# First raw-Bass version of the DLRM tower: table gathers, three interaction layers on a ring of product slots with split FP32R and plain FP32 matmuls, and the top MLP

A Trainium2 kernel in raw Bass, reviewed for correctness before it was run.

## The reference

~~~python
import numpy as np
import jax
import jax.numpy as jnp
def _softmax(x, axis=-1):
    return jax.nn.softmax(x, axis=axis)
def _gelu(x):
    return jax.nn.gelu(x, approximate=True)
def _silu(x):
    return jax.nn.silu(x)
def _sigmoid(x):
    return jax.nn.sigmoid(x)
def _layernorm(x, axis=-1, eps=1e-05):
    m = jnp.mean(x, axis=axis, keepdims=True)
    v = jnp.var(x, axis=axis, keepdims=True)
    return (x - m) / jnp.sqrt(v + eps)
def _scatter_add(tgt, idx, src, axis=0):
    return tgt.at[idx].add(src)
def _segment_sum(src, seg, n):
    return jax.ops.segment_sum(src, seg, n)
kernel_name = 'mk_dlrm_tower_d1_rec_r8_1eb9c9'
def setup_inputs(seed: int=0):
    np.random.seed(seed)
    _w = jnp.asarray
    def _rec_inputs():
        import jax
        import jax.numpy as jnp
        _tk = jax.random.key(seed)
        dense_ctx = jax.random.normal(jax.random.fold_in(_tk, 190), (1024, 16), jnp.float32)
        ids = jnp.stack([jax.random.randint(jax.random.fold_in(_tk, 200 + f), (1024,), 0, v, jnp.int32) for f, v in enumerate([125000, 1000, 1000, 125000, 1000, 125000, 12500, 1250, 1250, 125000, 1000, 1000, 12500, 12500, 12500, 1000, 1250, 125000, 1000, 1000, 125000, 1000, 125000, 1000, 125000, 125000, 12500, 1000, 1000, 125000, 1000, 12500, 1250, 12500, 125000, 12500, 12500, 125000, 125000])], axis=1)
        tbl_0 = 0.05 * jax.random.normal(jax.random.fold_in(_tk, 500 + 0), (125000, 16), jnp.float32)
        tbl_1 = 0.05 * jax.random.normal(jax.random.fold_in(_tk, 500 + 1), (1000, 16), jnp.float32)
        tbl_2 = 0.05 * jax.random.normal(jax.random.fold_in(_tk, 500 + 2), (1000, 16), jnp.float32)
        tbl_3 = 0.05 * jax.random.normal(jax.random.fold_in(_tk, 500 + 3), (125000, 16), jnp.float32)
        tbl_4 = 0.05 * jax.random.normal(jax.random.fold_in(_tk, 500 + 4), (1000, 16), jnp.float32)
        tbl_5 = 0.05 * jax.random.normal(jax.random.fold_in(_tk, 500 + 5), (125000, 16), jnp.float32)
        tbl_6 = 0.05 * jax.random.normal(jax.random.fold_in(_tk, 500 + 6), (12500, 16), jnp.float32)
        tbl_7 = 0.05 * jax.random.normal(jax.random.fold_in(_tk, 500 + 7), (1250, 16), jnp.float32)
        tbl_8 = 0.05 * jax.random.normal(jax.random.fold_in(_tk, 500 + 8), (1250, 16), jnp.float32)
        tbl_9 = 0.05 * jax.random.normal(jax.random.fold_in(_tk, 500 + 9), (125000, 16), jnp.float32)
        tbl_10 = 0.05 * jax.random.normal(jax.random.fold_in(_tk, 500 + 10), (1000, 16), jnp.float32)
        tbl_11 = 0.05 * jax.random.normal(jax.random.fold_in(_tk, 500 + 11), (1000, 16), jnp.float32)
        tbl_12 = 0.05 * jax.random.normal(jax.random.fold_in(_tk, 500 + 12), (12500, 16), jnp.float32)
        tbl_13 = 0.05 * jax.random.normal(jax.random.fold_in(_tk, 500 + 13), (12500, 16), jnp.float32)
        tbl_14 = 0.05 * jax.random.normal(jax.random.fold_in(_tk, 500 + 14), (12500, 16), jnp.float32)
        tbl_15 = 0.05 * jax.random.normal(jax.random.fold_in(_tk, 500 + 15), (1000, 16), jnp.float32)
        tbl_16 = 0.05 * jax.random.normal(jax.random.fold_in(_tk, 500 + 16), (1250, 16), jnp.float32)
        tbl_17 = 0.05 * jax.random.normal(jax.random.fold_in(_tk, 500 + 17), (125000, 16), jnp.float32)
        tbl_18 = 0.05 * jax.random.normal(jax.random.fold_in(_tk, 500 + 18), (1000, 16), jnp.float32)
        tbl_19 = 0.05 * jax.random.normal(jax.random.fold_in(_tk, 500 + 19), (1000, 16), jnp.float32)
        tbl_20 = 0.05 * jax.random.normal(jax.random.fold_in(_tk, 500 + 20), (125000, 16), jnp.float32)
        tbl_21 = 0.05 * jax.random.normal(jax.random.fold_in(_tk, 500 + 21), (1000, 16), jnp.float32)
        tbl_22 = 0.05 * jax.random.normal(jax.random.fold_in(_tk, 500 + 22), (125000, 16), jnp.float32)
        tbl_23 = 0.05 * jax.random.normal(jax.random.fold_in(_tk, 500 + 23), (1000, 16), jnp.float32)
        tbl_24 = 0.05 * jax.random.normal(jax.random.fold_in(_tk, 500 + 24), (125000, 16), jnp.float32)
        tbl_25 = 0.05 * jax.random.normal(jax.random.fold_in(_tk, 500 + 25), (125000, 16), jnp.float32)
        tbl_26 = 0.05 * jax.random.normal(jax.random.fold_in(_tk, 500 + 26), (12500, 16), jnp.float32)
        tbl_27 = 0.05 * jax.random.normal(jax.random.fold_in(_tk, 500 + 27), (1000, 16), jnp.float32)
        tbl_28 = 0.05 * jax.random.normal(jax.random.fold_in(_tk, 500 + 28), (1000, 16), jnp.float32)
        tbl_29 = 0.05 * jax.random.normal(jax.random.fold_in(_tk, 500 + 29), (125000, 16), jnp.float32)
        tbl_30 = 0.05 * jax.random.normal(jax.random.fold_in(_tk, 500 + 30), (1000, 16), jnp.float32)
        tbl_31 = 0.05 * jax.random.normal(jax.random.fold_in(_tk, 500 + 31), (12500, 16), jnp.float32)
        tbl_32 = 0.05 * jax.random.normal(jax.random.fold_in(_tk, 500 + 32), (1250, 16), jnp.float32)
        tbl_33 = 0.05 * jax.random.normal(jax.random.fold_in(_tk, 500 + 33), (12500, 16), jnp.float32)
        tbl_34 = 0.05 * jax.random.normal(jax.random.fold_in(_tk, 500 + 34), (125000, 16), jnp.float32)
        tbl_35 = 0.05 * jax.random.normal(jax.random.fold_in(_tk, 500 + 35), (12500, 16), jnp.float32)
        tbl_36 = 0.05 * jax.random.normal(jax.random.fold_in(_tk, 500 + 36), (12500, 16), jnp.float32)
        tbl_37 = 0.05 * jax.random.normal(jax.random.fold_in(_tk, 500 + 37), (125000, 16), jnp.float32)
        tbl_38 = 0.05 * jax.random.normal(jax.random.fold_in(_tk, 500 + 38), (125000, 16), jnp.float32)
        _rk = jax.random.fold_in(_tk, 7)
        W_top1 = 0.0606339 * jax.random.normal(jax.random.fold_in(_tk, 801), (272, 512), jnp.float32)
        W_top2 = 0.0441942 * jax.random.normal(jax.random.fold_in(_tk, 802), (512, 256), jnp.float32)
        W_top3 = 0.0625 * jax.random.normal(jax.random.fold_in(_tk, 803), (256, 1), jnp.float32)
        b_top1 = jnp.zeros((512,), jnp.float32)
        b_top2 = jnp.zeros((256,), jnp.float32)
        return (dense_ctx, ids, tbl_0, tbl_1, tbl_2, tbl_3, tbl_4, tbl_5, tbl_6, tbl_7, tbl_8, tbl_9, tbl_10, tbl_11, tbl_12, tbl_13, tbl_14, tbl_15, tbl_16, tbl_17, tbl_18, tbl_19, tbl_20, tbl_21, tbl_22, tbl_23, tbl_24, tbl_25, tbl_26, tbl_27, tbl_28, tbl_29, tbl_30, tbl_31, tbl_32, tbl_33, tbl_34, tbl_35, tbl_36, tbl_37, tbl_38, W_top1, b_top1, W_top2, b_top2, W_top3)
    dense_ctx, ids, tbl_0, tbl_1, tbl_2, tbl_3, tbl_4, tbl_5, tbl_6, tbl_7, tbl_8, tbl_9, tbl_10, tbl_11, tbl_12, tbl_13, tbl_14, tbl_15, tbl_16, tbl_17, tbl_18, tbl_19, tbl_20, tbl_21, tbl_22, tbl_23, tbl_24, tbl_25, tbl_26, tbl_27, tbl_28, tbl_29, tbl_30, tbl_31, tbl_32, tbl_33, tbl_34, tbl_35, tbl_36, tbl_37, tbl_38, W_top1, b_top1, W_top2, b_top2, W_top3 = _rec_inputs()
    def _L0_rec_setup():
        import jax, jax.numpy as jnp
        import numpy as np
        B, F0, D = (256, 39, 16)
        LAYER_SIZES = [128, 128, 128]
        key = jax.random.key(seed)
        ks = jax.random.split(key, 1 + 2 * len(LAYER_SIZES))
        inputs = jax.random.normal(ks[0], (B, F0, D), dtype=jnp.float32)
        out = {'inputs': inputs}
        field_nums = [F0]
        for i, size in enumerate(LAYER_SIZES):
            fk = field_nums[-1]
            fan_in = F0 * fk
            scale = np.sqrt(2.0 / (fan_in + size)).astype(np.float32)
            out[f'w{i}'] = jax.random.normal(ks[1 + 2 * i], (F0, fk, size), dtype=jnp.float32) * scale
            out[f'b{i}'] = jnp.zeros((size,), dtype=jnp.float32)
            field_nums.append(size // 2)
        return out
    _L0_rec_all = _L0_rec_setup()
    _L0_rec_in = {k: v for k, v in _L0_rec_all.items() if k in ('w0', 'w1', 'w2', 'b0', 'b1', 'b2')}
    del _L0_rec_all
    return {'dense_ctx': dense_ctx, 'ids': ids, 'tbl_0': tbl_0, 'tbl_1': tbl_1, 'tbl_2': tbl_2, 'tbl_3': tbl_3, 'tbl_4': tbl_4, 'tbl_5': tbl_5, 'tbl_6': tbl_6, 'tbl_7': tbl_7, 'tbl_8': tbl_8, 'tbl_9': tbl_9, 'tbl_10': tbl_10, 'tbl_11': tbl_11, 'tbl_12': tbl_12, 'tbl_13': tbl_13, 'tbl_14': tbl_14, 'tbl_15': tbl_15, 'tbl_16': tbl_16, 'tbl_17': tbl_17, 'tbl_18': tbl_18, 'tbl_19': tbl_19, 'tbl_20': tbl_20, 'tbl_21': tbl_21, 'tbl_22': tbl_22, 'tbl_23': tbl_23, 'tbl_24': tbl_24, 'tbl_25': tbl_25, 'tbl_26': tbl_26, 'tbl_27': tbl_27, 'tbl_28': tbl_28, 'tbl_29': tbl_29, 'tbl_30': tbl_30, 'tbl_31': tbl_31, 'tbl_32': tbl_32, 'tbl_33': tbl_33, 'tbl_34': tbl_34, 'tbl_35': tbl_35, 'tbl_36': tbl_36, 'tbl_37': tbl_37, 'tbl_38': tbl_38, 'W_top1': W_top1, 'b_top1': b_top1, 'W_top2': W_top2, 'b_top2': b_top2, 'W_top3': W_top3, 'L0_rec_w0': _L0_rec_in['w0'], 'L0_rec_w1': _L0_rec_in['w1'], 'L0_rec_w2': _L0_rec_in['w2'], 'L0_rec_b0': _L0_rec_in['b0'], 'L0_rec_b1': _L0_rec_in['b1'], 'L0_rec_b2': _L0_rec_in['b2']}
def reference(dense_ctx, ids, tbl_0, tbl_1, tbl_2, tbl_3, tbl_4, tbl_5, tbl_6, tbl_7, tbl_8, tbl_9, tbl_10, tbl_11, tbl_12, tbl_13, tbl_14, tbl_15, tbl_16, tbl_17, tbl_18, tbl_19, tbl_20, tbl_21, tbl_22, tbl_23, tbl_24, tbl_25, tbl_26, tbl_27, tbl_28, tbl_29, tbl_30, tbl_31, tbl_32, tbl_33, tbl_34, tbl_35, tbl_36, tbl_37, tbl_38, W_top1, b_top1, W_top2, b_top2, W_top3, L0_rec_w0, L0_rec_w1, L0_rec_w2, L0_rec_b0, L0_rec_b1, L0_rec_b2):
    import jax
    import jax.numpy as jnp
    def _L0_rec_ref(inputs, w0, w1, w2, b0, b1, b2):
        import jax, jax.numpy as jnp
        import numpy as np
        B, F0, D = (256, 39, 16)
        LAYER_SIZES = [128, 128, 128]
        x0 = inputs
        xk = inputs
        params = [(w0, b0), (w1, b1), (w2, b2)]
        n_layers = len(params)
        direct = []
        for idx, (W, b) in enumerate(params):
            z = jnp.einsum('bhd,bkd,hks->bsd', x0, xk, W) + b[None, :, None]
            z = jax.nn.relu(z)
            if idx != n_layers - 1:
                half = z.shape[1] // 2
                xk = z[:, :half, :]
                direct.append(z[:, half:, :])
            else:
                direct.append(z)
        logit = jnp.sum(jnp.concatenate(direct, axis=1), axis=-1)
        return logit
    e = jnp.stack([tbl_0[ids[:, 0]], tbl_1[ids[:, 1]], tbl_2[ids[:, 2]], tbl_3[ids[:, 3]], tbl_4[ids[:, 4]], tbl_5[ids[:, 5]], tbl_6[ids[:, 6]], tbl_7[ids[:, 7]], tbl_8[ids[:, 8]], tbl_9[ids[:, 9]], tbl_10[ids[:, 10]], tbl_11[ids[:, 11]], tbl_12[ids[:, 12]], tbl_13[ids[:, 13]], tbl_14[ids[:, 14]], tbl_15[ids[:, 15]], tbl_16[ids[:, 16]], tbl_17[ids[:, 17]], tbl_18[ids[:, 18]], tbl_19[ids[:, 19]], tbl_20[ids[:, 20]], tbl_21[ids[:, 21]], tbl_22[ids[:, 22]], tbl_23[ids[:, 23]], tbl_24[ids[:, 24]], tbl_25[ids[:, 25]], tbl_26[ids[:, 26]], tbl_27[ids[:, 27]], tbl_28[ids[:, 28]], tbl_29[ids[:, 29]], tbl_30[ids[:, 30]], tbl_31[ids[:, 31]], tbl_32[ids[:, 32]], tbl_33[ids[:, 33]], tbl_34[ids[:, 34]], tbl_35[ids[:, 35]], tbl_36[ids[:, 36]], tbl_37[ids[:, 37]], tbl_38[ids[:, 38]]], axis=1)
    z = _L0_rec_ref(e, L0_rec_w0, L0_rec_w1, L0_rec_w2, L0_rec_b0, L0_rec_b1, L0_rec_b2)
    z = z.reshape(z.shape[0], -1)
    h = jnp.concatenate([z, dense_ctx], axis=1)
    h = jnp.maximum(h @ W_top1 + b_top1, 0.0)
    h = jnp.maximum(h @ W_top2 + b_top2, 0.0)
    y = h @ W_top3
    return y
_drawn_inputs = setup_inputs
def setup_inputs(seed=0):
    import zlib
    import numpy as np
    out = dict(_drawn_inputs(seed))
    spreads = {'b_top1': (0.0, 2.0),
     'b_top2': (0.0, 2.0),
     'L0_rec_b0': (0.0, 0.353),
     'L0_rec_b1': (0.0, 0.532),
     'L0_rec_b2': (0.0, 0.8)}
    factors = {'tbl_0': 8.0,
     'tbl_1': 8.0,
     'tbl_2': 8.0,
     'tbl_3': 8.0,
     'tbl_4': 8.0,
     'tbl_5': 8.0,
     'tbl_6': 8.0,
     'tbl_7': 8.0,
     'tbl_8': 8.0,
     'tbl_9': 8.0,
     'tbl_10': 8.0,
     'tbl_11': 8.0,
     'tbl_12': 8.0,
     'tbl_13': 8.0,
     'tbl_14': 8.0,
     'tbl_15': 8.0,
     'tbl_16': 8.0,
     'tbl_17': 8.0,
     'tbl_18': 8.0,
     'tbl_19': 8.0,
     'tbl_20': 8.0,
     'tbl_21': 8.0,
     'tbl_22': 8.0,
     'tbl_23': 8.0,
     'tbl_24': 8.0,
     'tbl_25': 8.0,
     'tbl_26': 8.0,
     'tbl_27': 8.0,
     'tbl_28': 8.0,
     'tbl_29': 8.0,
     'tbl_30': 8.0,
     'tbl_31': 8.0,
     'tbl_32': 8.0,
     'tbl_33': 8.0,
     'tbl_34': 8.0,
     'tbl_35': 8.0,
     'tbl_36': 8.0,
     'tbl_37': 8.0,
     'tbl_38': 8.0,
     'L0_rec_w0': 8.0,
     'L0_rec_w1': 6.25,
     'L0_rec_w2': 4.829,
     'dense_ctx': 8.0}
    for name, (base, spread) in spreads.items():
        noise = np.random.default_rng([zlib.crc32(name.encode()), seed]).standard_normal(out[name].shape)
        drawn = base * np.exp(spread * noise) if base else spread * noise
        out[name] = jnp.asarray(drawn.astype(out[name].dtype))
    for name, factor in factors.items():
        out[name] = (out[name] * factor).astype(out[name].dtype)
    return out
~~~

## The kernel

A first version; none has passed the check yet.

The kernel gathers 39 embedding tables in chunks of 128 rows, transposes them, stores them to DRAM scratch and reloads them as shifted and paired copies. VectorE forms the field products, and TensorE contracts them with the layer weights. To shorten PE time, some product groups are split into an FP32R high part rounded by ScalarE and a low part subtracted by VectorE, and the rest stay in FP32. Layers of neighbouring steps are interleaved as 0, 2, 1 after a prologue that runs layers 0 and 1 of step 0, so that every engine has independent work; the MLP then reuses the pair buffers.

~~~python
import concourse.bass as bass
from concourse import mybir
FP32 = mybir.dt.float32
FP32R = mybir.dt.float32r
I32 = mybir.dt.int32
ALU = mybir.AluOpType
ACT = mybir.ActivationFunctionType
AX = mybir.AxisListType
B, F, D, S = 1024, 39, 16, 128
HALF = S // 2
CHUNK = 128
CHUNKS = B // CHUNK
QS = 4
SB = CHUNK // QS
N = SB * D
STEPS = CHUNKS * QS
SHIFTS = (F + 1) // 2
SLOTS = S // F
ROWS0 = SLOTS * F
TILES0 = -(-SHIFTS // SLOTS)
LAST0 = (SHIFTS - SLOTS * (TILES0 - 1)) * F
TILES = (F + 1) // 2
LASTT = (F - 2 * (TILES - 1)) * HALF
GT = 4
GROUPS = {0: [(0, 4), (4, TILES0)], 1: [(a, a + GT) for a in range(0, TILES, GT)]}
GROUPS[2] = GROUPS[1]
SPLIT = {0: (0, 1), 1: (0, 1, 2), 2: (2,)}
G_FIRST = len(GROUPS[0]) + len(GROUPS[1])
G_STEP = G_FIRST + len(GROUPS[2])
K_FIRST = len(SPLIT[0]) + len(SPLIT[1])
K_STEP = K_FIRST + len(SPLIT[2])
RING = 4
HRING = 2
J1, J2, DENSE = 512, 256, 16
MN = 512
def rows_of(layer, tile):
    if layer == 0:
        return LAST0 if tile == TILES0 - 1 else ROWS0
    return LASTT if tile == TILES - 1 else S
def tile_at(layer, t, split):
    at = 0
    for l in range(3):
        for g, (a, b) in enumerate(GROUPS[l]):
            if (g in SPLIT[l]) == split:
                if l == layer and a <= t < b:
                    return at + t - a
                at += b - a
    return at
def build(nc, dense, ids, tables, wa, wb, w1, w2, biases, wt1, bt1, wt2, bt2, wt3, ident, out):
    def sb(name, shape, dt=FP32):
        return nc.alloc_sbuf_tensor(name, shape, dt)
    sem = nc.alloc_semaphore
    x0_dram = nc.dram_tensor("x0_scratch", [STEPS, 2 * F, N], FP32).ap()
    ids_all = sb("ids_all", [CHUNK, CHUNKS, F], I32)
    ids_now = sb("ids_now", [CHUNK, F], I32)
    emb = sb("emb", [CHUNK, F * D])
    x0t = sb("x0t", [F, QS, D, SB])
    eye = sb("eye", [128, 128])
    x0_rep = sb("x0_rep", [ROWS0, N])
    x0_shift = sb("x0_shift", [ROWS0, TILES0, N])
    x0_pair = sb("x0_pair", [S, 2, TILES, N])
    x_dup = {1: sb("x1_dup", [S, N]), 2: sb("x2_dup", [S, N])}
    direct01 = sb("direct01", [S, N])
    direct2 = sb("direct2", [S, N])
    logit01 = sb("logit01", [S, B])
    logit2 = sb("logit2", [S, B])
    prod_ptr = nc.sbuf_base
    prod = sb("prod", [S, RING, GT, N])
    low = nc.alloc_sbuf_tensor_at("low", [S, RING, GT, N], FP32R, offset=prod_ptr)
    high = sb("high", [S, HRING, GT, N], FP32R)
    n32, nsp = tile_at(3, 0, False), tile_at(3, 0, True)
    w_32 = sb("w_32", [S, n32, S])
    w_hi = sb("w_hi", [S, nsp, S], FP32R)
    w_lo = sb("w_lo", [S, nsp, S], FP32R)
    bias = sb("bias", [S, 3])
    bias_t1 = sb("bias_t1", [128, J1 // 128])
    bias_t2 = sb("bias_t2", [128, J2 // 128])
    w_t3 = sb("w_t3", [128, J2 // 128])
    stage = prod[:, :, :, :].rearrange("p r g n -> p (r g n)").rearrange("p (t s) -> p t s", s=S)
    STAGE = {0: 0, 1: 2 * TILES0, 2: 2 * TILES0 + TILES}
    even = x0_pair[:, 0, :, :].rearrange("p t n -> p (t n)")
    odd = x0_pair[:, 1, :, :].rearrange("p t n -> p (t n)")
    w_t1 = even[:, 0:3 * J1].rearrange("p (k j) -> p k j", k=3)
    w_t2 = even[:, 3 * J1:3 * J1 + 4 * J2].rearrange("p (k j) -> p k j", k=4)
    dense_t = even[0:DENSE, 3 * J1 + 4 * J2:3 * J1 + 4 * J2 + B]
    y_row = even[0:1, 3 * J1 + 4 * J2 + B:3 * J1 + 4 * J2 + 2 * B]
    dense_in = even[:, 3 * J1 + 4 * J2 + 2 * B:3 * J1 + 4 * J2 + 2 * B + CHUNKS * DENSE].rearrange(
        "p (c f) -> p c f", f=DENSE)
    h1 = odd[:, 0:4 * B].rearrange("p (m b) -> p m b", m=4)
    h2 = odd[:, 4 * B:6 * B].rearrange("p (m b) -> p m b", m=2)
    z_ps = {l: nc.alloc_psum_tensor(f"z{l}_ps", [S, N], FP32) for l in range(3)}
    tr_ps = [nc.alloc_psum_tensor(f"tr{i}_ps", [S, N], FP32) for i in range(2)]
    MR = 3
    mlp_ps = [nc.alloc_psum_tensor(f"mlp{i}_ps", [128, MN], FP32) for i in range(MR)]
    s_ids, s_idsc, s_eye, s_dense = sem("ids_loaded"), sem("ids_copied"), sem("eye_loaded"), sem("dense_loaded")
    s_w, s_bias, s_wz = sem("weights_loaded"), sem("biases_loaded"), sem("weights_zeroed")
    s_xz = sem("x0_pads_zeroed")
    s_ws, s_wp = sem("weights_summed"), sem("weights_ready")
    s_emb = sem("emb_gathered")
    s_tr, s_trc, s_scr = sem("transposed"), sem("transposes_copied"), sem("x0_stored")
    s_shift, s_pair = sem("shifts_loaded"), [sem("pairs_loaded_even"), sem("pairs_loaded_odd")]
    s_prod, s_used = sem("products_ready"), sem("products_used")
    s_hi, s_lo = sem("high_ready"), sem("low_ready")
    s_z = {l: sem(f"z{l}_ready") for l in range(3)}
    s_x = {1: sem("x1_ready"), 2: sem("x2_ready")}
    s_d = {l: sem(f"direct{l}_ready") for l in range(3)}
    s_sum01, s_sum2 = sem("direct01_summed"), sem("direct2_summed")
    s_wt = sem("mlp_weights_loaded")
    s_dtr, s_dtc = sem("dense_transposed"), sem("dense_copied")
    s_m, s_mr = sem("mlp_product_ready"), sem("mlp_relu_done")
    s_out = sem("y_stored")
    def layers_of(c, q):
        if c is None:
            return (0, 1)
        return (2,) if q == QS - 1 and isinstance(c, int) and c == CHUNKS - 1 else (0, 2, 1)
    def start_of(c, q, layer):
        g, k = (0, 0) if c is None else (G_FIRST + G_STEP * q + G_STEP * QS * c, K_FIRST + K_STEP * q + K_STEP * QS * c)
        for l in layers_of(c, q):
            if l == layer:
                return g, k
            g, k = g + len(GROUPS[l]), k + len(SPLIT[l])
    def step_of(c, q, layer):
        return 0 if c is None else QS * c + (q + (0 if layer == 2 else 1))
    def slot_of(c, q, layer):
        last = isinstance(c, int) and c == CHUNKS - 1 and layers_of(c, q) == (2,)
        if c is None or last:
            return start_of(c, q, layer)
        return start_of(0, q, layer)
    block = nc.Block()
    with block:
        @block.sync
        def _(sp):
            sp.dma_start(ids_all[:, :, :], ids.rearrange("(c p) f -> p c f", p=CHUNK)).then_inc(s_ids, 16)
            sp.dma_start(eye[:, :], ident).then_inc(s_eye, 16)
            sp.wait_ge(s_wz, 1)
            full = ROWS0 * (TILES0 - 1)
            sp.dma_start(stage[0:ROWS0, 0:TILES0 - 1, :],
                         wa[0:full, :].rearrange("(t p) s -> p t s", p=ROWS0)).then_inc(s_w, 16)
            sp.dma_start(stage[0:LAST0, TILES0 - 1, :], wa[full:full + LAST0, :]).then_inc(s_w, 16)
            sp.dma_start(stage[F:ROWS0, TILES0, :], wb[F:ROWS0, :]).then_inc(s_w, 16)
            sp.dma_start(stage[0:ROWS0, TILES0 + 1:2 * TILES0 - 1, :],
                         wb[ROWS0:full, :].rearrange("(t p) s -> p t s", p=ROWS0)).then_inc(s_w, 16)
            sp.dma_start(stage[0:LAST0, 2 * TILES0 - 1, :], wb[full:full + LAST0, :]).then_inc(s_w, 16)
            for l, w in ((1, w1), (2, w2)):
                flat = w.rearrange("h k s -> (h k) s")
                n = S * (TILES - 1)
                sp.dma_start(stage[:, STAGE[l]:STAGE[l] + TILES - 1, :],
                             flat[0:n, :].rearrange("(t p) s -> p t s", p=S)).then_inc(s_w, 16)
                sp.dma_start(stage[0:LASTT, STAGE[l] + TILES - 1, :], flat[n:n + LASTT, :]).then_inc(s_w, 16)
            def row(i, r):
                return x0_dram[i, r, :]
            def load_shifts(i):
                for j in range(SLOTS):
                    tiles = len(range(j, SHIFTS, SLOTS))
                    at = row(i, j)
                    sp.dma_start(x0_shift[j * F:(j + 1) * F, 0:tiles, :],
                                 bass.AP(at.tensor, at.offset, [[N, F], [SLOTS * N, tiles], [1, N]])).then_inc(s_shift, 16)
                    sp.dma_start(x0_rep[j * F:(j + 1) * F, :], x0_dram[i, 0:F, :]).then_inc(s_shift, 16)
            def load_pairs(i, parity):
                for j in range(2):
                    tiles = len(range(j, F, 2))
                    at = row(i, j)
                    sp.dma_start(x0_pair[j * HALF:(j + 1) * HALF, parity, 0:tiles, :],
                                 bass.AP(at.tensor, at.offset, [[0, HALF], [2 * N, tiles], [1, N]])).then_inc(s_pair[parity], 16)
            def chunk(c):
                sp.wait_ge(s_scr, 32 * (c + 1))
                for q in range(QS):
                    i = QS * c + q
                    if not (isinstance(c, int) and i == 0):
                        if isinstance(c, int) and i == 1:
                            sp.wait_ge(s_prod, len(GROUPS[0]))
                        else:
                            sp.wait_ge(s_prod, G_STEP * i + (G_FIRST - 2 * G_STEP + len(GROUPS[0])))
                    load_shifts(i)
                    if not (isinstance(c, int) and i < 2):
                        sp.wait_ge(s_prod, G_STEP * i + (G_FIRST - 2 * G_STEP + len(GROUPS[0]) + len(GROUPS[2])))
                    load_pairs(i, q % 2)
            sp.wait_ge(s_xz, 1)
            chunk(0)
            with sp.Fori(1, CHUNKS) as c:
                chunk(c)
            sp.wait_ge(s_prod, start_of(CHUNKS - 1, QS - 2, 1)[0])
            sp.dma_start(dense_in, dense.rearrange("(c p) f -> p c f", p=CHUNK)).then_inc(s_dense, 16)
            sp.dma_start(w_t1[:, 0:2, :], wt1[0:2 * S, :].rearrange("(k p) j -> p k j", p=S)).then_inc(s_wt, 16)
            sp.dma_start(w_t1[0:DENSE, 2, :], wt1[2 * S:2 * S + DENSE, :]).then_inc(s_wt, 16)
            sp.dma_start(w_t2, wt2.rearrange("(k p) j -> p k j", p=128)).then_inc(s_wt, 16)
            sp.wait_ge(s_mr, 2 * 4 + 2 * 2 + 2)
            sp.dma_start(out.rearrange("b o -> o b"), y_row[:, :]).then_inc(s_out, 16)
            sp.wait_ge(s_out, 16)
        @block.gpsimd
        def _(pool):
            pool.wait_ge(s_ids, 16)
            def gather(c):
                nc.gpsimd.tensor_copy(ids_now[:, :], ids_all[:, c, :]).then_inc(s_idsc, 1)
                pool.wait_ge(s_idsc, c + 1)
                for f in range(F):
                    pool.indirect_dma_start(emb[:, f * D:(f + 1) * D], None, tables[f][:, :],
                                            bass.IndirectOffsetOnAxis(ap=ids_now[:, f:f + 1], axis=0)).then_inc(s_emb, 16)
            def store(c):
                pool.wait_ge(s_trc, QS * (c + 1))
                for half in range(2):
                    dst = x0_dram[bass.ds(QS * c, QS), half * F:(half + 1) * F, :]
                    pool.dma_start(dst.rearrange("q f n -> f q n"),
                                   x0t[:, :, :, :].rearrange("f q d b -> f q (d b)")).then_inc(s_scr, 16)
            gather(0)
            store(0)
            with pool.Fori(1, CHUNKS) as c:
                pool.wait_ge(s_tr, QS * c)
                pool.wait_ge(s_emb, 16 * F * c)
                gather(c)
                store(c)
        @block.tensor
        def _(pe):
            def transposes(c):
                pe.wait_ge(s_emb, 16 * F * (c + 1))
                rows = emb[:, :].rearrange("b (f d) -> b d f", d=D)
                for r in range(4):
                    if not (isinstance(c, int) and c == 0 and r < 2):
                        pe.wait_ge(s_trc, 4 * c + r - 1)
                    for d in range(4):
                        last = nc.tensor.transpose(tr_ps[r % 2][0:F, d * CHUNK:(d + 1) * CHUNK],
                                                   rows[:, 4 * r + d, :], eye[:, :])
                    last.then_inc(s_tr, 1)
            def layer(l, c, q, step):
                g0, k0 = start_of(c, q, l)
                sg, sk = slot_of(c, q, l)
                if not (isinstance(step, int) and step == 0):
                    pe.wait_ge(s_d[l], step)
                k = 0
                last_tile = GROUPS[l][-1][1] - 1
                for g, (a, b) in enumerate(GROUPS[l]):
                    slot = (sg + g) % RING
                    if g in SPLIT[l]:
                        hslot = (sk + k) % HRING
                        pe.wait_ge(s_hi, k0 + k + 1)
                        for t in range(a, b):
                            n, at = rows_of(l, t), tile_at(l, t, True)
                            p = high[0:n, hslot, t - a, :]
                            nc.tensor.matmul(z_ps[l][:, :], w_hi[0:n, at, :], p, start=(t == 0), stop=False)
                            nc.tensor.matmul(z_ps[l][:, :], w_lo[0:n, at, :], p, start=False, stop=False)
                        pe.wait_ge(s_lo, k0 + k + 1)
                        for t in range(a, b):
                            n, at = rows_of(l, t), tile_at(l, t, True)
                            last = nc.tensor.matmul(z_ps[l][:, :], w_hi[0:n, at, :], low[0:n, slot, t - a, :],
                                                    start=False, stop=(t == last_tile))
                        k += 1
                    else:
                        pe.wait_ge(s_prod, g0 + g + 1)
                        for t in range(a, b):
                            n, at = rows_of(l, t), tile_at(l, t, False)
                            last = nc.tensor.matmul(z_ps[l][:, :], w_32[0:n, at, :], prod[0:n, slot, t - a, :],
                                                    start=(t == 0), stop=(t == last_tile))
                    last.then_inc(s_used, 1)
            pe.wait_ge(s_eye, 16)
            transposes(0)
            pe.wait_ge(s_wp, 1)
            layer(0, None, 0, 0)
            layer(1, None, 0, 0)
            def body(c, q):
                if q == 1 and not (isinstance(c, int) and c == CHUNKS - 1):
                    transposes(c + 1)
                for l in layers_of(c, q):
                    layer(l, c, q, step_of(c, q, l))
            with pe.Fori(0, CHUNKS - 1) as c:
                for q in range(QS):
                    body(c, q)
            for q in range(QS):
                body(CHUNKS - 1, q)
            pe.wait_ge(s_dense, 16)
            for r in range(2):
                for j in range(4):
                    last = nc.tensor.transpose(tr_ps[r][0:DENSE, j * CHUNK:(j + 1) * CHUNK],
                                               dense_in[:, 4 * r + j, :], eye[:, :])
                last.then_inc(s_dtr, 1)
            pe.wait_ge(s_wt, 48)
            pe.wait_ge(s_dtc, 2)
            pe.wait_ge(s_sum01, STEPS)
            pe.wait_ge(s_sum2, STEPS)
            n = 0
            for nb in range(B // MN):
                cols = slice(nb * MN, (nb + 1) * MN)
                for m in range(J1 // 128):
                    if n >= MR:
                        pe.wait_ge(s_mr, n - MR + 1)
                    ps = mlp_ps[n % MR]
                    js = slice(m * 128, (m + 1) * 128)
                    nc.tensor.matmul(ps[:, :], w_t1[:, 0, js], logit01[:, cols], start=True, stop=False)
                    nc.tensor.matmul(ps[:, :], w_t1[:, 1, js], logit2[:, cols], start=False, stop=False)
                    nc.tensor.matmul(ps[:, :], w_t1[0:DENSE, 2, js], dense_t[:, cols],
                                     start=False, stop=True).then_inc(s_m, 1)
                    n += 1
            for nb in range(B // MN):
                cols = slice(nb * MN, (nb + 1) * MN)
                pe.wait_ge(s_mr, 4 * (nb + 1))
                for m in range(J2 // 128):
                    pe.wait_ge(s_mr, n - MR + 1)
                    js = slice(m * 128, (m + 1) * 128)
                    for k in range(4):
                        last = nc.tensor.matmul(mlp_ps[n % MR][:, :], w_t2[:, k, js], h1[:, k, cols],
                                                start=(k == 0), stop=(k == 3))
                    last.then_inc(s_m, 1)
                    n += 1
            for nb in range(B // MN):
                cols = slice(nb * MN, (nb + 1) * MN)
                pe.wait_ge(s_mr, 8 + 2 * (nb + 1))
                pe.wait_ge(s_mr, n - MR + 1)
                for k in range(2):
                    last = nc.tensor.matmul(mlp_ps[n % MR][0:1, :], w_t3[:, k:k + 1], h2[:, k, cols],
                                            start=(k == 0), stop=(k == 1))
                last.then_inc(s_m, 1)
                n += 1
        @block.scalar
        def _(act):
            with nc.allow_non_contiguous_dma("one column of biases"):
                for l in range(3):
                    act.dma_start(bias[:, l:l + 1], biases[l].unsqueeze(1)).then_inc(s_bias, 16)
                act.dma_start(bias_t1[:, :], bt1.rearrange("(m p) -> p m", p=128)).then_inc(s_bias, 16)
                act.dma_start(bias_t2[:, :], bt2.rearrange("(m p) -> p m", p=128)).then_inc(s_bias, 16)
                act.dma_start(w_t3[:, :], wt3.rearrange("(m p) o -> p (m o)", p=128)).then_inc(s_bias, 16)
            def copy_transposes(c):
                if not (isinstance(c, int) and c == 0):
                    act.wait_ge(s_scr, 32 * c)
                for r in range(4):
                    act.wait_ge(s_tr, 4 * c + r + 1)
                    nc.scalar.copy(x0t[:, :, 4 * r:4 * r + 4, :],
                                   tr_ps[r % 2][0:F, :].rearrange("f (d q b) -> f q d b", d=4, q=QS)).then_inc(s_trc, 1)
            def round_high(l, g, c, q):
                g0, k0 = start_of(c, q, l)
                sg, sk = slot_of(c, q, l)
                k = SPLIT[l].index(g)
                a, b = GROUPS[l][g]
                n = ROWS0 if l == 0 else S
                act.wait_ge(s_prod, g0 + g + 1)
                if not (c is None and sk + k < HRING):
                    act.wait_ge(s_used, g0 + g - groups_back(c, q, l, g, HRING) + 1)
                nc.scalar.copy(high[0:n, (sk + k) % HRING, 0:b - a, :],
                               prod[0:n, (sg + g) % RING, 0:b - a, :]).then_inc(s_hi, 1)
            def groups_back(c, q, l, g, back):
                order = [(y, x) for y in (() if c is None else (0, 2, 1)) + layers_of(c, q) for x in range(len(GROUPS[y]))]
                here = at = max(n for n, x in enumerate(order) if x == (l, g))
                while back:
                    at -= 1
                    back -= order[at][1] in SPLIT[order[at][0]]
                return here - at
            def relus(l, c, q, step):
                g0, _ = start_of(c, q, l)
                act.wait_ge(s_used, g0 + len(GROUPS[l]))
                first = isinstance(step, int) and step == 0
                if l < 2:
                    if not first:
                        act.wait_ge(s_prod, G_STEP * step + (G_FIRST - G_STEP + (0 if l == 0 else len(GROUPS[0]) + len(GROUPS[2]))))
                    nc.scalar.activation(x_dup[l + 1][0:HALF, :], z_ps[l][0:HALF, :], ACT.Relu, bias=bias[0:HALF, l:l + 1])
                    nc.scalar.activation(x_dup[l + 1][HALF:S, :], z_ps[l][0:HALF, :], ACT.Relu,
                                         bias=bias[0:HALF, l:l + 1]).then_inc(s_x[l + 1], 1)
                    if not first:
                        act.wait_ge(s_sum01, step)
                    nc.scalar.activation(direct01[l * HALF:(l + 1) * HALF, :], z_ps[l][HALF:S, :], ACT.Relu,
                                         bias=bias[HALF:S, l:l + 1]).then_inc(s_d[l], 1)
                else:
                    if not first:
                        act.wait_ge(s_sum2, step)
                    nc.scalar.activation(direct2[:, :], z_ps[l][:, :], ACT.Relu, bias=bias[:, l:l + 1]).then_inc(s_d[l], 1)
            def flow(layers, c, q, before):
                for l in layers:
                    for g in range(len(GROUPS[l])):
                        if g in SPLIT[l]:
                            round_high(l, g, c, q)
                        if g == 0 and before:
                            relus(*before)
                    before = (l, c, q, step_of(c, q, l))
                return before
            act.wait_ge(s_bias, 96)
            copy_transposes(0)
            before = flow((0, 1), None, 0, None)
            relus(*before)
            def body(c, q):
                if q == 1 and not (isinstance(c, int) and c == CHUNKS - 1):
                    copy_transposes(c + 1)
                relus(*flow(layers_of(c, q), c, q, None))
            with act.Fori(0, CHUNKS - 1) as c:
                for q in range(QS):
                    body(c, q)
            for q in range(QS):
                body(CHUNKS - 1, q)
            act.wait_ge(s_prod, start_of(CHUNKS - 1, QS - 2, 1)[0])
            for r in range(2):
                act.wait_ge(s_dtr, r + 1)
                nc.scalar.copy(dense_t[:, r * MN:(r + 1) * MN], tr_ps[r][0:DENSE, :]).then_inc(s_dtc, 1)
            n = 0
            for dst, b_col, m_tiles in ((h1, bias_t1, 4), (h2, bias_t2, 2)):
                for nb in range(B // MN):
                    for m in range(m_tiles):
                        act.wait_ge(s_m, n + 1)
                        nc.scalar.activation(dst[:, m, nb * MN:(nb + 1) * MN], mlp_ps[n % MR][:, :], ACT.Relu,
                                             bias=b_col[:, m:m + 1]).then_inc(s_mr, 1)
                        n += 1
            for nb in range(B // MN):
                act.wait_ge(s_m, n + 1)
                nc.scalar.copy(y_row[:, nb * MN:(nb + 1) * MN], mlp_ps[n % MR][0:1, :]).then_inc(s_mr, 1)
                n += 1
        @block.vector
        def _(dve):
            for t in (TILES0 - 1, TILES0, 2 * TILES0 - 1, STAGE[1] + TILES - 1):
                nc.vector.memset(stage[:, t, :], 0.0)
            nc.vector.memset(stage[:, STAGE[2] + TILES - 1, :], 0.0).then_inc(s_wz, 1)
            nc.vector.memset(x0_shift[:, TILES0 - 1, :], 0.0)
            nc.vector.memset(x0_pair[HALF:S, :, TILES - 1, :], 0.0).then_inc(s_xz, 1)
            dve.wait_ge(s_w, 9 * 16)
            nc.vector.tensor_tensor(stage[0:ROWS0, 0:TILES0, :], stage[0:ROWS0, 0:TILES0, :],
                                    stage[0:ROWS0, TILES0:2 * TILES0, :], ALU.add).then_inc(s_ws, 1)
            dve.wait_ge(s_ws, 1)
            def weights_of(split):
                for l in range(3):
                    n = ROWS0 if l == 0 else S
                    for g, (a, b) in enumerate(GROUPS[l]):
                        if (g in SPLIT[l]) == split:
                            at = tile_at(l, a, split)
                            yield stage[0:n, STAGE[l] + a:STAGE[l] + b, :], (slice(0, n), slice(at, at + b - a))
            for raw, at in weights_of(False):
                last = nc.vector.tensor_copy(w_32[at], raw)
            for raw, at in weights_of(True):
                last = nc.vector.tensor_copy(w_hi[at], raw)
            last.then_inc(s_ws, 1)
            dve.wait_ge(s_ws, 2)
            for raw, at in weights_of(True):
                last = nc.vector.tensor_tensor(w_lo[at], raw, w_hi[at].bitcast(FP32), ALU.subtract)
            last.then_inc(s_wp, 1)
            dve.wait_ge(s_wp, 1)
            def products(l, g, c, q, step, parity):
                g0, _ = start_of(c, q, l)
                sg, _ = slot_of(c, q, l)
                a, b = GROUPS[l][g]
                if not (c is None and sg + g < RING):
                    dve.wait_ge(s_used, g0 + g - RING + 1)
                slot = (sg + g) % RING
                if l == 0:
                    if g == 0:
                        dve.wait_ge(s_shift, 2 * SLOTS * 16 * (step + 1))
                    nc.vector.tensor_tensor(prod[0:ROWS0, slot, 0:b - a, :], x0_shift[:, a:b, :],
                                            x0_rep[:, :].unsqueeze(1).to_broadcast([ROWS0, b - a, N]),
                                            ALU.mult).then_inc(s_prod, 1)
                else:
                    if g == 0:
                        dve.wait_ge(s_x[l], step + 1)
                        if l == 1:
                            dve.wait_ge(s_pair[parity], 16 * (step + 2 - parity))
                    nc.vector.tensor_tensor(prod[:, slot, 0:b - a, :], x0_pair[:, parity, a:b, :],
                                            x_dup[l][:, :].unsqueeze(1).to_broadcast([S, b - a, N]),
                                            ALU.mult).then_inc(s_prod, 1)
            def low_parts(l, g, c, q):
                _, k0 = start_of(c, q, l)
                sg, sk = slot_of(c, q, l)
                k = SPLIT[l].index(g)
                a, b = GROUPS[l][g]
                n = ROWS0 if l == 0 else S
                slot = (sg + g) % RING
                dve.wait_ge(s_hi, k0 + k + 1)
                nc.vector.tensor_tensor(low[0:n, slot, 0:b - a, :], prod[0:n, slot, 0:b - a, :],
                                        high[0:n, (sk + k) % HRING, 0:b - a, :].bitcast(FP32), ALU.subtract).then_inc(s_lo, 1)
            def sum_direct(src, dst, step, ready, count):
                dve.wait_ge(ready, step + 1)
                nc.vector.tensor_reduce(dst[:, bass.ds(SB * step, SB)], src[:, :].rearrange("p (d b) -> p b d", d=D),
                                        AX.X, ALU.add).then_inc(count, 1)
            def flow(layers, c, q):
                due = None
                for l in layers:
                    step = step_of(c, q, l)
                    parity = 0 if c is None else (q + (0 if l == 2 else 1)) % 2
                    for g in range(len(GROUPS[l])):
                        products(l, g, c, q, step, parity)
                        if due:
                            low_parts(*due, c, q)
                        due = (l, g) if g in SPLIT[l] else None
                        if l == 2 and g == 1:
                            sum_direct(direct01, logit01, step, s_d[1], s_sum01)
                        if l == 1 and g == 1 and c is not None:
                            sum_direct(direct2, logit2, step - 1, s_d[2], s_sum2)
            flow((0, 1), None, 0)
            def body(c, q):
                flow(layers_of(c, q), c, q)
            with dve.Fori(0, CHUNKS - 1) as c:
                for q in range(QS):
                    body(c, q)
            for q in range(QS):
                body(CHUNKS - 1, q)
            sum_direct(direct2, logit2, STEPS - 1, s_d[2], s_sum2)
def kernel(dense_ctx, ids, W_top1, b_top1, W_top2, b_top2, W_top3,
           L0_rec_w0, L0_rec_w1, L0_rec_w2, L0_rec_b0, L0_rec_b1, L0_rec_b2, **tables):
    import numpy as np
    import concourse.bacc as bacc
    from concourse.bass_utils import run_bass_kernel_spmd
    nc = bacc.Bacc("TRN2", target_bir_lowering=False, num_devices=1)
    arrays = {}
    def given(name, a):
        arrays[name] = np.ascontiguousarray(a)
        return nc.dram_tensor(name, arrays[name].shape, mybir.dt.from_np(arrays[name].dtype), kind="ExternalInput").ap()
    h = np.tile(np.arange(F), SHIFTS)
    k = (h + np.repeat(np.arange(SHIFTS), F)) % F
    w0 = np.asarray(L0_rec_w0)
    args = [given("dense_ctx", dense_ctx), given("ids", ids), [given(f"tbl_{f}", tables[f"tbl_{f}"]) for f in range(F)],
            given("w0_hk", w0[h, k]), given("w0_kh", w0[k, h]), given("w1", L0_rec_w1), given("w2", L0_rec_w2),
            [given("b0", L0_rec_b0), given("b1", L0_rec_b1), given("b2", L0_rec_b2)],
            given("w_top1", W_top1), given("b_top1", b_top1), given("w_top2", W_top2), given("b_top2", b_top2),
            given("w_top3", W_top3), given("identity", np.eye(128, dtype=np.float32))]
    out = nc.dram_tensor("y", (B, 1), FP32, kind="ExternalOutput").ap()
    build(nc, *args, out)
    r = run_bass_kernel_spmd(nc, [arrays], core_ids=[0])
    return r.results[0]["y"]
~~~

## The check

The check is the build for the chip, then a run in the instruction-level simulator with its race detector on. The run must end, and the outputs must be finite and agree with the reference within bounds. The ways it can end:

A. it passes
B. a data race: two accesses to the same memory (SBUF, PSUM or DRAM) that nothing orders, a PSUM bank conflict among them
C. a semaphore race: a wait that different increments can meet, or an increment or clear that is not ordered with a wait and can change what the wait sees
D. deadlock or hang: instructions wait on each other for ever, whether the build finds the cycle, the simulator stops, or the run times out
E. NaN or inf turns up in an output or on the way
F. wrong values: finite, but they differ from the reference by more than the check allows
G. a read of memory that was never written or still holds another tile's data, or an access out of bounds
H. the build refuses the kernel: no space, an operand or instruction that the hardware rules do not allow, or a check of the builder such as low-precision accumulation
I. the chip stops the program with an error

## The review, before the run

Constants: `TILES0` = 7, `TILES` = 20, two groups in layer 0, five each in layers 1 and 2, `G_FIRST` = 7, `G_STEP` = 12, `K_FIRST` = 5, `K_STEP` = 6.

**Space.** The SBUF tensors sum to about 212,330 bytes per partition. The Trainium skill's SBUF page leaves about 208 KiB (212,992 bytes) after the descriptor scratch, so this fits with little to spare. PSUM uses 3 + 2 + 3 = 8 banks. `stage` needs 54 of the 64 tiles that `prod` offers.

**Ring slots.** Slot phases repeat because 48 % 4 = 0 and 24 % 2 = 0. `products` waits for `g0 + g - RING + 1`, which covers the slot's previous group. `groups_back` gives 4 for the first split group of step (0,0), which is prologue group 3 and correct.

**Loads.** `s_w` gets 9 × 16. `s_shift` gains 96 per step and `s_pair` 32 per load, and both match their waits. Reloads are held by `s_prod`. The zeroed pads are ordered by `s_xz`.

**Gather and transposes.** `ids_now`, `emb`, `x0t` and `tr_ps` are guarded by `s_emb`, `s_tr`, `s_scr` and `s_trc`. The dense transposes reuse `tr_ps` safely, since `s_dense` follows all 32 copies through `s_scr`.

**MLP.** `s_wt` reaches 48 and `s_mr` reaches 14. `even` is free once layer 2 of step 30 has its products.

**Layout and numerics.** Shifts 0 to 19 cover each unordered pair once, and shift 0 of `wb` stays zero. Pair row p of tile t is h = 2t + p // 64, matching the flattened weights. The split keeps hi·hi, lo·hi and hi·lo.

**Steady-state order (0, 2, 1).** Low part (0,1) is issued after `products(2,0)`, which needs `x2` of the earlier step and, for its ring slot, earlier groups used. ScalarE runs layer 0's relus at group 0 of layer 2, before it rounds group (1,0). No cycle appears there.

**Prologue order (0, 1): the place to distrust most.** Layer 1 follows layer 0 of the same step directly, with no layer 2 between them. VectorE's `flow((0, 1), None, 0)` issues the following in order:

1. `products(0,0)`
2. `products(0,1)`
3. `low_parts(0,0)`, leaving `due = (0, 1)`
4. `products(1,0)`
5. `low_parts(0,1)`

Step 4 stops at `dve.wait_ge(s_x[l], step + 1)`, that is `s_x[1] >= 1`. Only `relus(0, ...)` on ScalarE raises `s_x[1]`, and it first waits `s_used >= 2`. PE raises `s_used` to 2 only after group 1 of layer 0, which waits `pe.wait_ge(s_lo, k0 + k + 1)` = 2. The second `s_lo` increment is step 5, queued behind step 4. The cycle is therefore VectorE → ScalarE → PE → VectorE. The ring check does not enter, since group 2 is below `RING`.

ScalarE closes a second cycle by itself. In its `flow`, `round_high(l, g, c, q)` precedes `if g == 0 and before: relus(*before)`. Group 0 of layer 1 is in `SPLIT[1]`, so ScalarE waits `s_prod >= 3` before running `relus(0)`. The third product is `products(1,0)`, which needs that relu. Moving VectorE's low part alone would not free the kernel.

Both cycles use integer counts in straight-line code, so no timing avoids them. `s_prod` stops at 2, `s_lo` at 1 and `s_used` at 1.

**What could come first.** A build refusal is possible: SBUF space is tight, `low` aliases `prod` through `nc.sbuf_base`, and partial indices such as `w_hi[at]` must be accepted. The base before `prod` is already aligned, so the alias should match. Every access made before the stall is ordered by a wait, so no earlier race is seen.

Chances: A 1%, B 2%, C 1%, D 87%, E 1%, F 1%, G 1%, H 5%, I 1%.

Forecast: D

## The result

The version deadlocked.

~~~text
DeadlockException: Deadlock detected!
simulate(): machine quiescent with 40 timeline(s) still parked — deadlock:
  core 0 I-1701: parked on SemWait { wait: SyncWait { sync_type: semaphore, id: 117, ant_name: Some("products_ready"), wait_mode: sem_ge_imm, wait_value: Some(3), wait_reg: None }, receive_overhead_ns: 4 }
  core 0 I-2159: parked on SemWait { wait: SyncWait { sync_type: semaphore, id: 124, ant_name: Some("x1_ready"), wait_mode: sem_ge_imm, wait_value: Some(1), wait_reg: None }, receive_overhead_ns: 11 }
  core 0 I-2751: parked on SemWait { wait: SyncWait { sync_type: semaphore, id: 112, ant_name: Some("transposes_copied"), wait_mode: sem_ge_reg, wait_value: None, wait_reg: Some("Pool_tmp_507") }, receive_overhead_ns: 8 }
  core 0 I-567: parked on DeviceAcquire { device: Engine { engine: PE, component: WAIT_STAGE }, role: OTHER, parts: DeviceParts { mask: 65535, mode: 0 } }
  core 0 I-567: parked on SemWait { wait: SyncWait { sync_type: semaphore, id: 120, ant_name: Some("low_ready"), wait_mode: sem_ge_imm, wait_value: Some(2), wait_reg: None }, receive_overhead_ns: 29 }
  core 0 I-568: parked on DeviceAcquire { device: Engine { engine: PE, component: WAIT_STAGE }, role: OTHER, parts: DeviceParts { mask: 65535, mode: 0 } }
  core 0 I-569: parked on DeviceAcquire { device: Engine { engine: PE, component: WAIT_STAGE }, role: OTHER, parts: DeviceParts { mask: 65535, mode: 0 } }
  core 0 I-571: parked on DeviceAcquire { device: Engine { engine: PE, component: WAIT_STAGE }, role: OTHER, parts: DeviceParts { mask: 65535, mode: 0 } }
  core 0 I-572: parked on DeviceAcquire { device: Engine { engine: PE, component: WAIT_STAGE }, role: OTHER, parts: DeviceParts { mask: 65535, mode: 0 } }
  core 0 I-573: parked on DeviceAcquire { device: Engine { engine: PE, component: WAIT_STAGE }, role: OTHER, parts: DeviceParts { mask: 65535, mode: 0 } }
  core 0 I-574: parked on DeviceAcquire { device: Engine { engine: PE, component: WAIT_STAGE }, role: OTHER, parts: DeviceParts { mask: 65535, mode: 0 } }
  core 0 I-575: parked on DeviceAcquire { device: Engine { engine: PE, component: WAIT_STAGE }, role: OTHER, parts: DeviceParts { mask: 65535, mode: 0 } }
  core 0 I-582: parked on DeviceAcquire { 
~~~

## The repair

A later version passed the same check. Against the failing version:

~~~diff
--- before.py
+++ after.py
@@ -109,6 +109,7 @@
     s_dtr, s_dtc = sem("dense_transposed"), sem("dense_copied")
     s_m, s_mr = sem("mlp_product_ready"), sem("mlp_relu_done")
     s_out = sem("y_stored")
+    s_pe_note, s_pool_note = sem("transposes_begun"), sem("gathers_begun")
     def layers_of(c, q):
         if c is None:
             return (0, 1)
@@ -193,6 +194,7 @@
             def gather(c):
                 nc.gpsimd.tensor_copy(ids_now[:, :], ids_all[:, c, :]).then_inc(s_idsc, 1)
                 pool.wait_ge(s_idsc, c + 1)
+                pool.sem_inc(s_pool_note, 1)
                 for f in range(F):
                     pool.indirect_dma_start(emb[:, f * D:(f + 1) * D], None, tables[f][:, :],
                                             bass.IndirectOffsetOnAxis(ap=ids_now[:, f:f + 1], axis=0)).then_inc(s_emb, 16)
@@ -217,6 +219,7 @@
                 for r in range(4):
                     if not (isinstance(c, int) and c == 0 and r < 2):
                         pe.wait_ge(s_trc, 4 * c + r - 1)
+                    pe.sem_inc(s_pe_note, 1)
                     for d in range(4):
                         last = nc.tensor.transpose(tr_ps[r % 2][0:F, d * CHUNK:(d + 1) * CHUNK],
                                                    rows[:, 4 * r + d, :], eye[:, :])
@@ -368,11 +371,13 @@
                         if g == 0 and before:
                             relus(*before)
                     before = (l, c, q, step_of(c, q, l))
+                    if c is None:
+                        relus(*before)
+                        before = None
                 return before
             act.wait_ge(s_bias, 96)
             copy_transposes(0)
-            before = flow((0, 1), None, 0, None)
-            relus(*before)
+            flow((0, 1), None, 0, None)
             def body(c, q):
                 if q == 1 and not (isinstance(c, int) and c == CHUNKS - 1):
                     copy_transposes(c + 1)
@@ -475,6 +480,9 @@
                             sum_direct(direct01, logit01, step, s_d[1], s_sum01)
                         if l == 1 and g == 1 and c is not None:
                             sum_direct(direct2, logit2, step - 1, s_d[2], s_sum2)
+                    if c is None and due:
+                        low_parts(*due, c, q)
+                        due = None
             flow((0, 1), None, 0)
             def body(c, q):
                 flow(layers_of(c, q), c, q)
~~~

## Which parts matter

Each of these was run through the same check:

- the repair without its part at lines 196 to 196 (from `for f in range(F):`) of the failing version: passed the check
- the repair without its part at lines 220 to 220 (from `for d in range(4):`) of the failing version: passed the check
- only the part of the repair at lines 112 to 112 (from `def layers_of(c, q):`) of the failing version: deadlocked, as before
- only the part of the repair at lines 374 to 375 (from `before = flow((0, 1), None, 0, None)`) of the failing version: deadlocked, as before
- only the part of the repair at lines 478 to 478 (from `flow((0, 1), None, 0)`) of the failing version: deadlocked, as before
- the repair without its part at lines 371 to 371 (from `return before`) of the failing version: deadlocked, as before

## Why

The fault is in the prologue, where `flow((0, 1), None, 0)` runs layer 0 and then layer 1 of the same step. Layer 1 needs layer 0's output, but two pieces of code finish layer 0 only after layer 1 has begun.

**VectorE order.** `flow` issues `products(0,0)`, `products(0,1)`, `low_parts(0,0)`, `products(1,0)` and only then `low_parts(0,1)`. Inside `products(1,0)`, `dve.wait_ge(s_x[l], step + 1)` asks for `s_x[1]` >= 1. The multiply that raises `s_prod` to 3 comes after that wait. So does the second increment of `s_lo`.

**ScalarE order.** `flow` runs `round_high(0,0)`, `round_high(0,1)` and `round_high(1,0)`, then `relus(*before)` for layer 0. `round_high(1,0)` waits `s_prod` >= `g0 + g + 1` = 2 + 0 + 1 = 3. The only producer of the first `s_x[1]` is the relu after it.

VectorE therefore waits for a relu that stands behind ScalarE's wait, and ScalarE waits for a product that stands behind VectorE's wait. PE has finished group 0 of layer 0, so `s_used` is 1. It then waits for `s_lo` 2, which is queued behind VectorE's stall.

The message shows these three waits: `products_ready` 3 (ScalarE), `x1_ready` 1 (VectorE) and `low_ready` 2 (PE). The PE WAIT_STAGE lines that are printed name I-567 itself, which carries the `low_ready` wait, and instructions numbered after it. The `transposes_copied` wait on a register is the GpSimd `store` in trip c = 1. It wants 4 × 2 = 8 and has 4, because ScalarE copies the second chunk only after the prologue. It is a victim.

A second cycle lies behind the first. `relus(0)` would wait `s_used` >= 2, PE would need `s_lo` 2, and that low part still sits behind `products(1,0)`.

In the loop the order is 0, 2, 1. Group 0 of layer 2 is not split, so ScalarE reaches layer 0's relus there. `low_parts(0,1)` follows `products(2,0)`, which waits for an earlier layer 1 output and for earlier groups to free its ring slot, not for layer 0's relus of this pass.

**The repair.** Three parts act together:

- In ScalarE's `flow`, `if c is None:` runs `relus(*before)` at the end of each prologue layer, so layer 0's relu precedes `round_high(1,0)`. The repair without this part still deadlocked.
- The call becomes `flow((0, 1), None, 0, None)` with no trailing relus. This matches the first part, which returns `None` and has already run layer 1's relus. Alone it deadlocked.
- In VectorE's `flow`, `if c is None and due:` issues `low_parts(0,1)` before layer 1 starts. Alone it deadlocked, because ScalarE's wait was unchanged.

These cure the order of events and do not merely quiet a check.

`s_pe_note`, `s_pool_note` and their `sem_inc` lines have nothing to do with the fault. No wait in the diff uses them, and the repair passed without either increment taken singly. Declaring them alone deadlocked.

**Not settled.** The three parts without any of the note semaphores were not run. The two ScalarE parts without VectorE's flush were not run either; the code predicts that the second cycle would then stop the kernel. The deadlock list is cut short.

## On a chip

It would hang on a chip too: the waits are fixed counts in straight-line code, so no timing can satisfy them. The Trainium skill's page "Debugging Trainium Hangs" lists an unsatisfiable set of semaphore waits as a cause of kernel hangs; no chip run is shown.

## The review in hindsight

The review was right. The deciding step was to list the prologue as a separate order, "Layer 1 follows layer 0 of the same step directly, with no layer 2 between them", and to set each wait against the increments queued behind it. Its final counts `s_prod` 2 and `s_lo` 1 agree with the waits the tool printed, and `s_used` 1 follows from where PE stopped.

Its claim that "Moving VectorE's low part alone would not free the kernel" is borne out: that part run alone deadlocked.

The emphasis was slightly off. The review led with VectorE → ScalarE → PE → VectorE, with ScalarE waiting for `s_used` >= 2. ScalarE never gets that far, since the tool shows it parked on `products_ready` 3 in front of the relu. The cycle that the parked waits show is the one put second; the first is real in the code but is not the wait ScalarE reaches. "ScalarE closes a second cycle by itself" is also loose, because that cycle needs VectorE's wait on `s_x[1]`.

## What to carry to other kernels

When an interleaved schedule has a prologue or tail with another layer order, trace that order on its own: work that fills the gap in the loop may be missing there. For each engine, list the waits in code order and ask whether any increment that a partner needs stands behind one of them. When a cycle is found, look for another behind it: here, moving VectorE's deferred low part alone still deadlocked, as did the repair without ScalarE's early relu.
